# A change to a kernel

A Trainium2 kernel in raw Bass for eight cores. Each change is traced through the code before it is run; then its result is given, and at the end why.

## The inputs

From the reference program:

~~~python
kernel_name = 'mk_adaln_d1_jaxref_r8_8dbf39'
~~~

The reference program's inputs, by name, type and shape, before any split over the cores:

~~~text
L0_attn_x: float32 [8, 512, 128]
L0_attn_in_proj_w: float32 [256, 128]
L0_attn_in_proj_b: float32 [256]
L0_attn_conv_w: float32 [128, 1, 4]
L0_attn_conv_b: float32 [128]
L0_attn_A_log: float32 [128, 32]
L0_attn_B_w: float32 [32, 128]
L0_attn_B_b: float32 [32]
L0_attn_C_w: float32 [32, 128]
L0_attn_C_b: float32 [32]
L0_attn_dt_w: float32 [128, 128]
L0_attn_dt_b: float32 [128]
L0_attn_out_w: float32 [128, 128]
L0_attn_out_b: float32 [128]
L0_attn_ln_g: float32 [128]
L0_attn_ln_beta: float32 [128]
L0_ffn_Wg: float32 [128, 16]
L0_ffn_W1: float32 [16, 128, 256]
L0_ffn_b1: float32 [16, 256]
L0_ffn_W11: float32 [16, 128, 256]
L0_ffn_b11: float32 [16, 256]
L0_ffn_W2: float32 [16, 256, 128]
L0_ffn_b2: float32 [16, 128]
L0_ffn_Ws1: float32 [128, 512]
L0_ffn_bs1: float32 [512]
L0_ffn_Ws11: float32 [128, 512]
L0_ffn_bs11: float32 [512]
L0_ffn_Ws2: float32 [512, 128]
L0_ffn_bs2: float32 [128]
L0_c: float32 [8, 128]
L0_wmod: float32 [128, 768]
~~~

## The kernel

This version passes the check below. Parts that the changes do not touch are left out, as marked.

~~~python
from contextlib import ExitStack
import numpy as np
import concourse.bass as bass
from concourse import mybir
F32 = mybir.dt.float32
F32R = mybir.dt.float32r
ALU = mybir.AluOpType
ACT = mybir.ActivationFunctionType
AX = mybir.AxisListType
CORES = 8
T, D, N = 512, 128, 32
E, H, HS = 16, 256, 512
P = 128
TT = T // P
NB = 2
TB = T // NB
BT = TB // P
CHUNK = 64
KC = TB // CHUNK
DL = P // N
# ... lines 21 to 23 left out
SHARED = HS // H
NE = SHARED + E
MH = H // P
WE = 2 * H + MH * D + 2 * MH
# ... lines 28 to 31 left out
CONST = dict(ct=P, cols=16, ident=P, win=2 * D, wdt=D, wb=P, wc=P, alog_d=N, restart=TB, wout=D, wg=E,
             lng=D, lnb=D, order=E, ysel=2 * N - DL, sel=N, alog_t=TILES)
IN_B, CONV_W, CONV_B, B_B, C_B, DT_B, OUT_B, BS2 = 0, 2, 6, 7, 8, 9, 10, 11
SIZES = [6, 7, 7, 6, 6]
FIRST = [sum(SIZES[:i]) for i in range(len(SIZES))]
NG = len(SIZES)
GM = max(SIZES)
STEPS = NB * NG
NU = STEPS * KC
HALF = NU // NB
SEG = 2 * CHUNK + 1
BRING = CRING = 3
IRING = 2
SRING = 4
# ... lines 46 to 53 stand in the diff
    def __init__(self, eng, sem):
        self.eng, self.sem, self.n = eng, sem, 0
    def __call__(self, ins):
        ins.then_inc(self.sem, 1)
        self.n += 1
    def wait(self, but=0):
        self.eng.wait_ge(self.sem, self.n - but)
def schedule():
    def share(n, k):
        return range(-(-n * k // KC), -(-n * (k + 1) // KC))
    def sums(u):
        step, k = divmod(u, KC)
        out = []
        if k == 0 and step and step % NG == 0:
            out += [("ysum_last", u - 1)]
        elif k and step % NG == NG - 1:
            out += [("ysum_part", u - 1)]
# ... lines 71 to 77 stand in the diff
        if u < HALF:
            out += [("d", u), ("seed", u)]
        else:
            if x is not None:
                out += [("hid", x)] + [("h11", x + 1)] * (x + 1 < NE)
            out += [("seed", u)]
# ... lines 84 to 100 stand in the diff
        if k == 0:
            out += [("load_b", step + BRING - 1)] * (BRING <= step + BRING - 1 < STEPS)
        if k == KC - 1:
            out += [("load_c", step + CRING - 1)] * (CRING <= step + CRING - 1 < STEPS)
        if step + 1 < STEPS:
            n = SIZES[(step + 1) % NG]
            out += [("inv", (step + 1, j)) for j in (share(n, k) if step else range(n * max(k - 1, 0) // (KC - 1), n * k // (KC - 1)))]
        out += [("scan", u)]
        if u == 2:
            out += [("prod", 1)]
        if k == KC - 1 and u < HALF:
# ... lines 112 to 131 stand in the diff
            beside = beside + [("load_w", w)]
            w += 1
# ... lines 134 to 141 stand in the diff
        weights = [("load_w", w)] if w < NE else []
        w += len(weights)
        if v < len(first):
            items += unit(u, weights + first[v][0], None, first[v][1], [("norm2", 0)] * (v == 2))
        else:
            beside = list(weights)
# ... lines 148 to 156 stand in the diff
        items += m
# ... lines 158 to 164 stand in the diff
        if j == 3:
# ... lines 166 to 175 stand in the diff
    with ExitStack() as ctx:
        def sb(name, cols, dt=F32, parts=P):
            return ctx.enter_context(nc.sbuf_tensor(name, [parts, cols], dt))
        def bank(name, n=1):
            return ctx.enter_context(nc.psum_tensor(name, [P, 512 * n], F32))
# ... lines 181 to 193 left out
        wmod_sb, b2_sb = sb("wmod_sb", 6 * D), sb("b2_sb", D, F32, E)
        Wall = sb("WE", NE * WE)
        W = [Wall[:, k * WE:(k + 1) * WE] for k in range(NE)]
# ... lines 197 to 202 left out
        SA, CA, SB, CB, SAB = (mc[:, i:i + 1] for i in range(5))
        gab, sgn, mag = sb("gab", 2 * D), sb("sgn", 2 * D), sb("mag", 2 * D)
# ... lines 205 to 207 left out
        Xn, hT, hbT = sb("Xn", T), sb("hT", T), sb("hbT", T)
        XC = sb("XC", T + KW - 1)
        XS, ZG = sb("XS", T), sb("ZG", T)
# ... lines 211 to 216 left out
        SC = sb("SC", N)
        DD = [sb(f"DD{i}", GM * SEG) for i in range(2)]
        yg = sb("yg", TB)
        om, X2n = sb("om", TB), sb("X2n", TB)
        h2T = [sb(f"h2T{b}", TB) for b in range(NB)]
# ... lines 222 to 229 stand in the diff
        y_order = sb("y_order", P)
        h2H, h2L = sb("h2H", TB, F32R), sb("h2L", TB, F32R)
        W1H, W1L = ([sb(f"{n}{e}", 2 * H, F32R) for e in range(DEDICATED)] for n in ("W1H", "W1L"))
        with ExitStack() as ring:
            def rows_of(name, count):
                return [ring.enter_context(nc.sbuf_tensor(f"{name}{i}", [P, GM * TB], F32)) for i in range(count)]
            Bt, Ct, IV = rows_of("Bt", BRING), rows_of("Ct", CRING), rows_of("IV", IRING)
# ... lines 237 to 239 left out
        EB = [bank(f"e_{i}", 2) for i in range(2)]
        YSA = bank("y_sum")
        F0 = bank("f0")
        F12 = bank("f12", 2)
        F = [F0, F12[:, 0:512], F12[:, 512:1024]]
# ... lines 245 to 248 left out
        B0_PS = F[1][:, 0:SIZES[0] * CHUNK]
        XC_PARTS = [slice(0, TB + 2 * KW), slice(TB + 2 * KW, T)]
        O_PS = [F[0], EB[0][:, 0:512]]
        H2_PS = [F[1], EB[1][:, 0:512]]
        LG_PS = [F[2], EB[0][:, 512:1024]]
# ... lines 254 to 259 stand in the diff
            return u - (3 if u < HALF else 2)
        def h1_bank(x):
            return F[x % 2][:, :]
        def h11_bank(x):
# ... lines 264 to 276 stand in the diff
        b_loaded = [sem(f"b_loaded{i}") for i in range(BRING)]
        w_loaded = [sem(f"w_loaded{e}") for e in range(NE)]
        c_loaded = [sem(f"c_loaded{i}") for i in range(CRING)]
        g_loaded = [sem(f"g_loaded{i}") for i in range(GRING)]
        bc_stored = [sem(f"bc_stored{i}") for i in range(NB)]
        def s(name):
            return sems[name]
        def blk(t, b):
            return t[:, b * TB:(b + 1) * TB]
        def tiles(ap, w=D):
            return ap.rearrange("p (j d) -> p j d", d=w)
        def where(u):
            step, k = divmod(u, KC)
            b, g = divmod(step, NG)
            return step, k, b, FIRST[g], SIZES[g]
        def inverses_before(step):
            return 2 * SIZES[0] + sum(SIZES[j % NG] for j in range(step))
        def segs(t, n):
            return t[:, 0:n * SEG].rearrange("p (n e) -> p n e", e=SEG)
# ... lines 296 to 303 stand in the diff
                         ).then_inc(g_loaded[n % GRING], 16)
        block = ctx.enter_context(nc.Block())
        @block.sync
        def _(sp):
            def consts_in(a, z, done):
                sp.dma_start(cs[:, a:z], consts[:, a:z]).then_inc(s(done), 16)
            sp.dma_start(X[:, :], x).then_inc(s("ld_x"), 16)
            consts_in(at["ident"][0], at["wdt"][0], "ld_id")
            sp.wait_ge(s("ld_x"), 16)
# ... lines 313 to 318 stand in the diff
                r0 = b * 2 * N + row0 + n0
                src = BCD[r0:r0 + n, :].rearrange("n t -> (n t)")
                return sp.dma_start(tile[:, 0:n * TB], src.unsqueeze(0).broadcast_to([P, n * TB]))
            def store_rows(b):
                sp.wait_ge(s("bc_ready"), b + 1)
                sp.dma_start(BCD[b * 2 * N:(b + 1) * 2 * N, :], blk(BC, b)).then_inc(bc_stored[b], 16)
                sp.wait_ge(bc_stored[b], 16)
            def load_w(k):
                sp.dma_start(W[k], wexp[k]).then_inc(w_loaded[k], 16)
# ... lines 328 to 334 stand in the diff
                if what == "load_b":
                    sp.wait_ge(s("d_done"), KC * (i - BRING + 1))
                    rows(i, 0, Bt[i % BRING]).then_inc(b_loaded[i % BRING], 16)
                elif what == "load_c":
                    sp.wait_ge(s("ysum_done"), i - CRING + 1)
                    rows(i, N, Ct[i % CRING]).then_inc(c_loaded[i % CRING], 16)
                elif what == "store_rows":
                    store_rows(i)
                elif what == "load_w":
                    load_w(i)
# ... lines 345 to 357 stand in the diff
                    sp.dma_start(blk(out, i), blk(X2, i)).then_inc(s("stored"), 16)
            sp.wait_ge(s("stored"), 16 * NB)
        @block.gpsimd
        def _(pool):
            gp = nc.gpsimd
            own = Chain(pool, s("pool_own"))
            gp.memset(mexp[:, :], -0.5).then_inc(s("mexp_set"), 1)
            gp.memset(XC[:, :], 0.0).then_inc(s("xc_set"), 1)
            for t in bcols:
                gp.memset(t[:, :], 0.0).then_inc(s("bcols_ready"), 1)
            for t in DD:
                gp.memset(t[:, :], 0.0).then_inc(s("d_set"), 1)
            pool.wait_ge(s("d_set"), 2)
            for t in DD:
                gp.memset(segs(t, GM)[:, :, 0:1], HUGE).then_inc(s("d_set"), 1)
            pool.wait_ge(s("mexp_set"), 1)
            def inv_std(n, w):
                pool.wait_ge(s("var_ready"), n + 1)
                gp.tensor_tensor(rstd[:, 0:w], ve[:, 0:w], mexp[:, 0:w], ALU.pow).then_inc(s("rstd_ready"), 1)
            inv_std(0, TT)
            pool.wait_ge(s("ld_id"), 16)
            gp.tensor_copy(y_order[:, :].rearrange("p (g u l) -> p g u l", g=G, l=DL),
                           cst("ident").rearrange("p (u g l) -> p g u l", g=G, l=DL)).then_inc(s("order_ready"), 1)
            gp.tensor_tensor(bsel[:, :], cst("ident")[:, 0:NBIAS], cst("ident")[:, LOW:KB], ALU.add
                             ).then_inc(s("bsel_ready"), 1)
            for what, i in items:
# ... lines 384 to 390 stand in the diff
                                     ).then_inc(s("ub_done"), 1)
                    if i == 14:
                        own.wait()
                        gp.tensor_tensor(tiles(XG[:, :]), tiles(X[:, :]), gbias[:, :].unsqueeze(1).broadcast_to([P, TT, D]),
                                         ALU.add).then_inc(s("xg_done"), 1)
# ... lines 396 to 402 stand in the diff
                    pool.wait_ge(s("gab_in"), 2)
                    pool.wait_ge(s("ld_c2"), 32)
                    own(gp.tensor_scalar(sgn[:, :], gab[:, :], 0.0, 2.0, ALU.is_ge, ALU.mult))
                    own(gp.tensor_scalar(mag[:, :], mag[:, :], 0.25, None, ALU.max))
                    own.wait()
                    own(gp.tensor_scalar(sgn[:, :], sgn[:, :], -1.0, None, ALU.add))
                    own.wait()
                    own(gp.tensor_tensor(gab[:, :], sgn[:, :], mag[:, :], ALU.mult))
                    own.wait()
# ... lines 412 to 420 left out
                elif what == "mid1":
                    inv_std(1 + 2 * i, BT)
                elif what == "mid2":
                    inv_std(2 + 2 * i, BT)
                elif what == "lo" and i < DEDICATED:
# ... lines 426 to 446 stand in the diff
            ident = cst("ident")
            pe.wait_ge(s("sct_ready"), 1)
            pe.wait_ge(s("ld_m1"), 16)
            for m in range(2):
                last = mm(MOD_PS[:, m:m + 1], wmod_sb[:, m * D:(m + 1) * D], sct[:, 0:1], start=True, stop=True)
            last.then_inc(s("mod_ps"), 1)
            pe.wait_ge(s("ld_id"), 16)
            for j in range(TT):
                pe.wait_ge(s("xn_ready"), j + 1)
                tr(HT_PS[:, j * P:(j + 1) * P], Xn[:, j * P:(j + 1) * P], ident).then_inc(s("hT_ps"), 1)
            for n, r in enumerate(XC_PARTS):
                pe.wait_ge(s("hT_ready"), n + 1)
                mm(XC_PS[n][:, r], cst("win")[:, 0:D], hT[:, r], start=True, stop=True).then_inc(s("inp_ps"), 1)
            mm(Z_PS[:, :], cst("win")[:, D:2 * D], hT[:, :], start=True, stop=True).then_inc(s("inp_ps"), 1)
            pe.wait_ge(s("ld_c1"), 16)
            def steps(b):
# ... lines 463 to 465 left out
                cols = blk(XS, b)
                mm(BC_PS[b][0:N, :], cst("wb")[:, 0:N], cols, start=True, stop=True)
                mm(BC_PS[b][N:2 * N, :], cst("wc")[:, 0:N], cols, start=True, stop=True).then_inc(s("bc_ps"), 1)
                mm(DT_PS[b], cst("wdt"), cols, start=True, stop=True).then_inc(s("dt_ps"), 1)
# ... lines 470 to 479 left out
            pe.wait_ge(s("ld_m2"), 16)
# ... lines 481 to 486 left out
            pe.wait_ge(s("order_ready"), 1)
# ... lines 488 to 493 left out
            def first_layer(dst, x, c0):
                b, e = divmod(x, NE)
                to = [dst[:, m * TB:(m + 1) * TB] for m in range(MH)]
                if b == 0:
# ... lines 498 to 512 stand in the diff
                       start=m == 0, stop=False, skip_group_check=True)
                for m in range(MH):
                    last = mm(to[m], W[e][:, part[m]], h2T[b][:, :], start=False, stop=m == MH - 1, skip_group_check=True)
                return last
            def second(x):
                b, e = divmod(x, NE)
                if e == 0:
                    for j in range(BT):
                        mm(YACC[b][:, j * D:(j + 1) * D], col(BS2).broadcast_to([P, P]), ident, start=b > 0 and j == 0,
                           stop=False, skip_group_check=True)
# ... lines 523 to 536 stand in the diff
                    step, j = i
                    pe.wait_ge(s("prod_done"), KC * (step + 1))
                    if i == (0, 0):
                        pe.wait_ge(s("dtv_ready"), 2)
# ... lines 541 to 552 left out
                elif what == "res":
                    if i == 0:
                        pe.wait_ge(s("brows_ready"), 2)
                    else:
                        pe.wait_ge(s("prod_done"), NU - 1)
                    for j in range(BT):
                        cols = slice(j * P, (j + 1) * P)
                        mm(O_PS[i][:, cols], blk(hbT, i)[:, cols], ident, start=j == 0, stop=False, skip_group_check=True)
                elif what == "mid0":
                    pe.wait_ge(s("yg_done"), i + 1)
                    if i == 0:
                        pe.wait_ge(s("ld_c2"), 32)
                    for j in range(BT):
                        cols = slice(j * P, (j + 1) * P)
                        last = mm(O_PS[i][:, cols], yg[:, cols], cst("wout"), start=False, stop=j == BT - 1, skip_group_check=True)
                    last.then_inc(s("o_ps"), 1)
                elif what == "mid3":
                    pe.wait_ge(s("xn2_ready"), i + 1)
                    for j in range(BT):
# ... lines 572 to 593 stand in the diff
                    for layer in range(2):
                        last = tr(F[0][0:KB, layer * P:(layer + 1) * P], bcols[layer][:, :], ident)
                    last.then_inc(s("brows_ps"), 1)
                elif what == "h1":
# ... lines 598 to 604 stand in the diff
                        pe.wait_ge(s("a1_ready"), i - 1)
                    first_layer(h1_bank(i), i, 0).then_inc(s("h1_ps"), 1)
                elif what == "h11":
                    if i == 0:
                        pe.wait_ge(s("gT_ready"), 1)
                    elif i <= NE:
                        pe.wait_ge(s("hid_done"), i)
                    else:
                        if i == NE + 1:
                            pe.wait_ge(s("lg_read"), NB)
                        pe.wait_ge(s("hid_done"), i - 1)
                    first_layer(h11_bank(i), i, H).then_inc(s("h11_ps"), 1)
# ... lines 617 to 622 left out
        def _(act):
            A = nc.scalar.activation
            own = Chain(act, s("act_own"))
            a, z = at["ct"][0], at["ident"][0]
            act.dma_start(cs[:, a:z], consts[:, a:z]).then_inc(s("ld_ct"), 16)
            act.dma_start(wmod_sb[:, 0:2 * D], wmod[:, 0:2 * D]).then_inc(s("ld_m1"), 16)
            act.dma_start(wmod_sb[:, 2 * D:], wmod[:, 2 * D:]).then_inc(s("ld_m2"), 16)
            nc.scalar.preload_act_table_set("silu_and_others")
            act.wait_ge(s("ld_ct"), 16)
            A(sct[:, :], cst("ct"), ACT.Silu).then_inc(s("sct_ready"), 1)
            act.wait_ge(s("hT_ps"), TT)
            act.wait_ge(s("modc_ready"), 1)
            for r in XC_PARTS:
                A(hT[:, r], HT_PS[:, r], ACT.Identity, scale=CA, bias=SA).then_inc(s("hT_ready"), 1)
            act.wait_ge(s("xc_set"), 1)
            for n, r in enumerate(XC_PARTS):
                act.wait_ge(s("inp_ps"), n + 1)
                A(XC[:, XPAD + r.start:XPAD + r.stop], XC_PS[n][:, r], ACT.Identity, bias=col(IN_B)).then_inc(s("xc_ready"), 1)
            A(hbT[:, :], HT_PS[:, :], ACT.Identity, scale=CA, bias=SAB).then_inc(s("hT_ready"), 1)
            def xs(b):
                act.wait_ge(s("conv_done"), b + 1)
                A(blk(XS, b), blk(XS, b), ACT.Silu).then_inc(s("xs_ready"), 1)
            def soft(b):
                act.wait_ge(s("dtv_ready"), b + 1)
                A(blk(DT, b), blk(DT, b), ACT.Exp).then_inc(s("dte_ready"), 1)
                act.wait_ge(s("dte_ready"), b + 1)
                A(blk(DT, b), blk(DT, b), ACT.Ln, bias=1.0).then_inc(s("dtl_ready"), 1)
# ... lines 650 to 656 left out
            A(ZG[:, :], Z_PS[:, :], ACT.Silu, bias=col(IN_B + 1)).then_inc(s("z_ready"), 1)
# ... lines 658 to 662 left out
            own.wait()
            own(A(negA[:, :], absA[:, :], ACT.Identity, scale=-1.0))
            own.wait()
            for what, i in items:
                if what == "exp":
# ... lines 668 to 674 left out
                    for j in range(n):
                        last = A(eb(i)[:, j * SEG + 1:(j + 1) * SEG].rearrange("p (t w) -> p t w", w=2), c, ACT.Exp,
                                 scale=absA[:, n0 + j:n0 + j + 1])
# ... lines 678 to 685 left out
                elif what == "inv":
# ... lines 687 to 691 left out
                    A(IV[step % IRING][:, j * TB:(j + 1) * TB], blk(CC, b), ACT.Exp,
                      scale=negA[:, FIRST[g] + j:FIRST[g] + j + 1]).then_inc(s("inv_done"), 1)
                elif what == "soft":
                    soft(i)
                elif what == "mods":
                    act.wait_ge(s("modr_ps"), 1)
                    A(gab[:, :], MODR_PS[:, 0:2 * D], ACT.Identity).then_inc(s("gab_in"), 1)
                    A(mag[:, :], MODR_PS[:, 0:2 * D], ACT.Abs).then_inc(s("gab_in"), 1)
                    A(SB, MODC_PS[:, 0:1], ACT.Identity).then_inc(s("modb_ready"), 1)
                    A(CB, MODC_PS[:, 1:2], ACT.Identity, bias=1.0).then_inc(s("modb_ready"), 1)
                elif what == "sums":
                    ratios(i)
                elif what == "mid0" and i == 0:
                    nc.scalar.preload_act_table_set("exp_and_others")
# ... lines 706 to 714 stand in the diff
                        act.wait_ge(s("ysum_done"), STEPS)
                    nc.scalar.copy(W1H[i][:, :], W[i][:, 0:2 * H]).then_inc(s("hi_ready"), 1)
                elif what == "mid4":
                    act.wait_ge(s("lgd_ready"), i + 1)
                    A(ex[:, :], rp[:, :], ACT.Exp).then_inc(s("ex_ready"), 1)
                    if i:
                        nc.scalar.preload_act_table_set("silu_and_others")
                elif what == "gate_rows":
# ... lines 723 to 738 stand in the diff
                        last = nc.scalar.copy(brows[layer][0:KB, :], F[0][0:KB, layer * P:(layer + 1) * P])
                    last.then_inc(s("bhi_ready"), 1)
                elif what == "act1":
                    b, e = divmod(i, NE)
                    if i >= SRING:
                        act.wait_ge(s("hid_done"), i - SRING + 1)
                    act.wait_ge(s("h1_ps"), i + 1)
                    if b == 0:
                        A(S[i % SRING][:, :], h1_bank(i), ACT.Tanh, scale=0.5).then_inc(s("a1_ready"), 1)
                    else:
                        for m in range(MH):
                            last = A(S[i % SRING][:, m * TB:(m + 1) * TB], h1_bank(i)[:, m * TB:(m + 1) * TB], ACT.Silu,
                                     bias=W[e][:, WE_B1 + m:WE_B1 + m + 1])
                        last.then_inc(s("a1_ready"), 1)
        @block.vector
        def _(dve):
            V = nc.vector
            own = Chain(dve, s("dve_own"))
            def stats(src, n, w):
                for j in range(w):
                    own(V.bn_stats(st[:, 6 * j:6 * j + 6], src[:, j * P:(j + 1) * P]))
                own.wait()
                for j in range(w):
                    own(V.bn_aggr(mv[:, 2 * j:2 * j + 2], st[:, 6 * j:6 * j + 6]))
                own.wait()
                V.tensor_scalar(ve[:, 0:w], mv[:, 1:2 * w:2], EPS, None, ALU.add).then_inc(s("var_ready"), 1)
            dve.wait_ge(s("ld_x"), 16)
            stats(X, 0, TT)
            dve.wait_ge(s("rstd_ready"), 1)
            for j in range(TT):
                V.tensor_scalar(Xn[:, j * P:(j + 1) * P], X[:, j * P:(j + 1) * P], mv[:, 2 * j:2 * j + 1],
                                rstd[:, j:j + 1], ALU.subtract, ALU.mult).then_inc(s("xn_ready"), 1)
            dve.wait_ge(s("mod_ps"), 1)
            own(V.tensor_copy(mc[:, 0:2], MOD_PS[:, 0:2]))
            own.wait()
            own(V.tensor_scalar(CA, CA, 1.0, None, ALU.add))
            own(V.tensor_tensor(SAB, SA, col(OUT_B), ALU.add))
            own.wait()
# ... lines 777 to 779 left out
            dve.wait_ge(s("ld_c1"), 16)
            V.tensor_scalar(absA[:, :], cst("alog_d"), -5.0, 2.0, ALU.max, ALU.min).then_inc(s("abs_in"), 1)
            def conv(b):
# ... lines 783 to 786 left out
                for k in range(1, KW):
                    own.wait()
# ... lines 789 to 802 left out
            def sums(b):
# ... lines 804 to 806 left out
                own.wait()
                own(V.tensor_tensor_scan(c0, cst("restart"), dt, 0.0, ALU.mult, ALU.add))
                own.wait()
# ... lines 810 to 812 left out
                V.scalar_tensor_tensor(out=blk(U, b), in0=dt, scalar=-1.0 / LIMIT, in1=blk(XS, b),
                                       op0=ALU.mult, op1=ALU.mult).then_inc(s("u_ready"), 1)
# ... lines 815 to 819 left out
                V.scalar_tensor_tensor(out=ka[:, 1:KC], in0=c[:, 0:KC - 1, CHUNK - 1], scalar=-1.0,
                                       in1=c0[:, 1:KC, m], op0=ALU.mult, op1=ALU.subtract).then_inc(s("kap_ready"), 1)
# ... lines 822 to 831 left out
            def largest(best, src):
                own(V.tensor_reduce(best, e3(src), AX.X, ALU.max))
                own.wait()
            def first_largest(best, src, pick):
                own(V.tensor_tensor(e3(pick), e3(src), over_e(best), ALU.is_equal))
                own.wait()
                own(V.tensor_tensor(e3(pick), e3(pick), cst("order").unsqueeze(1).broadcast_to([P, BT, E]), ALU.mult))
                own.wait()
                own(V.tensor_reduce(place[:, :], e3(pick), AX.X, ALU.max))
                own.wait()
                own(V.tensor_tensor(e3(pick), e3(pick), over_e(place[:, :]), ALU.is_equal))
                own.wait()
            for what, i in items:
                if what == "ub" and i == 0:
                    dve.wait_ge(s("d_set"), 4)
# ... lines 847 to 849 left out
                    V.tensor_tensor(segs(DD[0], n)[:, :, 1:SEG:2], B0_PS.rearrange("p (n t) -> p n t", t=CHUNK),
                                    U[:, 0:CHUNK].unsqueeze(1).broadcast_to([P, n, CHUNK]), ALU.mult).then_inc(s("ub0_done"), 1)
                    dve.wait_ge(s("ub0_done"), 1)
                elif what == "seed":
                    step, k, b, n0, n = where(i)
                    dve.wait_ge(s("exp_done"), i + 1)
                    to = segs(eb(i), n)[:, :, 0]
                    if k:
                        if i == 1:
                            dve.wait_ge(s("r_ready"), 1)
                        own.wait()
# ... lines 861 to 867 left out
                elif what == "d":
# ... lines 869 to 873 left out
                    V.tensor_tensor(d, e, chunk(Bt[step % BRING], n, k) if i else d, ALU.mult).then_inc(s("d_done"), 1)
                elif what == "scan":
                    step, k, b, n0, n = where(i)
                    own.wait()
# ... lines 878 to 880 left out
                elif what == "save":
                    step, k, b, n0, n = where(i)
                    own.wait()
                    own(V.tensor_copy(SC[:, n0:n0 + n], segs(eb(i), n)[:, :, SEG - 1]))
                elif what == "prod":
                    step, k, b, n0, n = where(i)
                    dve.wait_ge(s("wc_done"), i + 1)
                    own.wait()
                    r = chunk(Ct[step % CRING], n, k)
                    V.tensor_tensor(r, segs(eb(i), n)[:, :, 2:SEG:2], r, ALU.mult).then_inc(s("prod_done"), 1)
# ... lines 891 to 893 left out
                    sums(i)
                elif what == "lo" and i >= DEDICATED:
                    dve.wait_ge(s("hi_ready"), i + 1)
                    V.tensor_tensor(W1L[i][:, :], W[i][:, 0:2 * H], W1H[i][:, :].bitcast(F32), ALU.subtract
# ... lines 898 to 903 stand in the diff
                    V.scalar_tensor_tensor(out=yg[:, :], in0=YSA[:, 0:TB], scalar=LIMIT, in1=blk(ZG, i),
                                           op0=ALU.mult, op1=ALU.mult).then_inc(s("yg_done"), 1)
                elif what == "mid1":
                    dve.wait_ge(s("o_ps"), i + 1)
# ... lines 908 to 913 left out
                elif what == "mid2":
                    own.wait()
                    dve.wait_ge(s("rstd_ready"), 2 + 2 * i)
# ... lines 917 to 921 left out
                    own.wait()
                    stats(blk(X2, i), 2 + 2 * i, BT)
                elif what == "norm2":
                    dve.wait_ge(s("rstd_ready"), 3 + 2 * i)
# ... lines 926 to 929 left out
                elif what == "mid4":
                    dve.wait_ge(s("lg_ps"), i + 1)
                    V.tensor_copy(lg[:, :], LG_PS[i][:, 0:BT * E]).then_inc(s("lg_read"), 1)
# ... lines 933 to 939 left out
                    own.wait()
# ... lines 941 to 943 left out
                    own.wait()
                elif what == "mid5":
                    dve.wait_ge(s("ex_ready"), i + 1)
                    own(V.tensor_tensor(ex[:, :], ex[:, :], pick1[:, :], ALU.mult))
                    own.wait()
                    own(V.tensor_reduce(gsum[:, :], e3(ex[:, :]), AX.X, ALU.add))
                    own.wait()
                    own(V.reciprocal(grec[:, :], gsum[:, :]))
                    own.wait()
                    V.tensor_tensor(e3(gt[:, :]), e3(ex[:, :]), over_e(grec[:, :]), ALU.mult).then_inc(s("gt_ready"), 1)
                elif what == "q":
                    dve.wait_ge(s("a1_ready"), i + 1)
                    V.scalar_tensor_tensor(out=S[i % SRING][:, :], in0=S[i % SRING][:, :], scalar=1.0, in1=h1_bank(i),
                                           op0=ALU.add, op1=ALU.mult).then_inc(s("q_done"), 1)
                elif what == "hid":
                    b, e = divmod(i, NE)
# ... lines 960 to 969 stand in the diff
                        V.scalar_tensor_tensor(out=HID[i % 2][:, :], in0=h11_bank(i), scalar=0.5, in1=S[i % SRING][:, :],
                                               op0=ALU.mult, op1=ALU.mult).then_inc(s("hid_done"), 1)
                    else:
                        for m in range(MH):
                            r = slice(m * TB, (m + 1) * TB)
                            last = V.scalar_tensor_tensor(out=HID[i % 2][:, r], in0=h11_bank(i)[:, r],
                                                          scalar=W[e][:, WE_B11 + m:WE_B11 + m + 1], in1=S[i % SRING][:, r],
                                                          op0=ALU.add, op1=ALU.mult)
                        last.then_inc(s("hid_done"), 1)
                elif what == "bias_low":
                    dve.wait_ge(s("bhi_ready"), 1)
# ... lines 981 to 989 stand in the diff
def kernel(**inputs):
    import concourse.bacc as bacc
    from concourse.bass_utils import run_bass_kernel_spmd
    arrays, shared = lay_out(inputs)
# ... lines 994 to 1003 left out
def lay_out(inputs):
# ... lines 1005 to 1013 left out
    cols = np.zeros((P, CONST["cols"]), np.float32)
# ... lines 1015 to 1017 left out
    cols[:, B_B] = np.tile(a("B_b"), DL)
    cols[:, C_B] = np.tile(a("C_b"), DL)
# ... lines 1020 to 1048 left out
~~~

## The check

Each version is built for the chip and then run in the instruction-level simulator with its race detector on. The run must end, and the outputs must be finite and agree with the reference within bounds. A version can fail by a data race, a semaphore race, a deadlock, NaN or inf, wrong values, a read of memory that it has not written, or a refusal by the build. The simulator fills memory that was never written with NaN and refuses most reads of bytes that still belong to an earlier tile.

## Change 1, to the kernel above

~~~diff
--- before.py
+++ after.py
@@ -46,8 +46,7 @@
 GRING = 4
 WE_B1, WE_B11 = WE - 2 * MH, WE - MH
 EARLY_W = 0
-DEDICATED, LOWS = 4, [0, 1, 2, 3, 6]
-GPE = 2
+DEDICATED, LOWS = 4, [0, 0, 0, 1, 3]
 NBIAS, LOW = NE * MH, 64
 KB = LOW + NBIAS
 class Chain:
@@ -71,7 +70,7 @@
         if step % NG:
             out += [("ysum", (step - 1, j)) for j in share(SIZES[(step - 1) % NG], k)]
         return out
-    def unit(u, beside=(), experts=None, late=(), before_d=()):
+    def unit(u, beside=(), experts=None, late=(), before_d=(), last=False):
         step, k = divmod(u, KC)
         x = experts
         out = []
@@ -84,17 +83,17 @@
         if u > 1:
             out += [("prod", 0 if u == 2 else u - 1), ("wc", u)]
         out += sums(u)
-        if x is not None:
+        if x is not None and not last:
             out += [("second", x)]
         if u >= HALF:
             out += list(before_d) + [("d", u)]
         ahead = u + (2 if u < HALF - 1 else 1)
         if ahead < NU and u != HALF - 2:
             out += [("exp", ahead)]
-        if u + 1 < NU:
+        if u + 1 < NU and u != 2:
             out += [("ub", u + 1)]
         if u == 1:
-            out += [("wc", 0), ("wc", 1)]
+            out += [("ub", 3), ("wc", 0), ("wc", 1)]
         out += list(beside)
         if x is not None:
             out += q(x + 2) * (x + 2 < NE) + h1(x + 4) * (x + 4 < NE)
@@ -112,20 +111,20 @@
             out += [("save", u)]
         return out + list(late)
     def h1(x):
-        return [("h1", x), ("act1", x)] + [("gate", x)] * (x >= NE)
+        return [("h1", x), ("act1", x)]
     def q(x):
         return [("q", x), ("gate", x)]
     def second_half(x):
         out = [("h11", x + 1)] * (NE + 1 < x + 1 < NB * NE) + [("hid", x)]
         if x + 2 < NB * NE:
             out += h1(x + 2)
-        out += [("second", x)]
-        e, wait = divmod(x - NE, 2)
-        return out + [("lo", DEDICATED + LOWS[-1] + e)] * (wait == 0 and e < NE - DEDICATED - LOWS[-1])
+        out += [("gate_t", 1)] * (x == NE + SHARED)
+        out += [("second", x)] + [("acc_from", 1)] * (x == NE + SHARED) + [("acc", x - 1)] * (x > NE + SHARED)
+        return out + [("lo", DEDICATED + LOWS[-1] + x - NE)] * (x - NE < NE - DEDICATED - LOWS[-1])
     items = [("exp", 0), ("ub", 0), ("steps", 1), ("exp", 1), ("ratios", 0)]
     w = EARLY_W
     for u in range(HALF):
-        beside = {0: [("inv0", 0), ("inv0", 1)], 1: [("inv0", 2)], 4: [("store_rows", 1), ("load_bias", 0)], 6: [("soft", 1)],
+        beside = {0: [("inv0", 0), ("inv0", 1), ("inv0", 2)], 4: [("store_rows", 1), ("load_bias", 0)], 6: [("soft", 1)],
                   7: [("sums", 1)], 8: [("mods", 0)], 9: [("guards", 0)], 10: [("bias", 0)], 12: [("brows", 0)],
                   14: [("bias_low", 0)], 16: [("res", 0)]}.get(u, [])
         if u >= 4 and w < NE:
@@ -134,8 +133,8 @@
         items += unit(u, beside)
     first = [([], [("gate_y", 0), ("mid0", 0)]),
              ([("warm", 6), ("mid1", 0)], [("mid2", 0), ("warm", 6)]),
-             ([("mid3", 0), ("h1", 0), ("h1", 1)], [("mid4", 0), ("act1", 0), ("act1", 1)]),
-             ([("mid5", 0)], [("h11", 0)] + q(0) + q(1) + h1(2) + h1(3) + [("gate_rows", 0)])]
+             ([("mid3", 0), ("logits", 0), ("h1", 0), ("h1", 1)], [("mid4", 0), ("act1", 0), ("act1", 1)]),
+             ([("mid5", 0), ("gate_t", 0)], [("h11", 0)] + q(0) + q(1) + h1(2) + h1(3) + [("gate_rows", 0)])]
     x, split = 0, 0
     for u in range(HALF, NU):
         v = u - HALF
@@ -148,9 +147,9 @@
             if v >= 8 and v % 3 == 0 and split < DEDICATED:
                 beside += [("hi", split), ("lo", split)]
                 split += 1
-            items += unit(u, beside, x)
+            items += unit(u, beside, x, last=u == NU - 1)
             x += 1
-    items += [("res", 1), ("prod", NU - 1), ("ysum_last", NU - 1), ("gate_y", 1)]
+    items += [("prod", NU - 1), ("ysum_last", NU - 1), ("gate_y", 1), ("res", 1), ("second", x - 1)]
     rest = [[("hid", y)] + [("h11", y + 1)] * (y + 1 < NE) + [("second", y)] for y in range(x, NE)]
     mids = [[("mid0", 1)], [("mid1", 1)], [("mid2", 1)], [("norm2", 1), ("mid3", 1)]]
     for j, m in enumerate(mids):
@@ -158,7 +157,7 @@
         if rest:
             items += rest.pop(0)
             if not rest:
-                items += [("warm", 5)]
+                items += [("warm", 6)]
         if j < 3:
             items += [("hi", e) for e in range(DEDICATED + 5 * j, min(DEDICATED + 5 * j + 5, NE))]
         items += [("lo", e) for e in range(DEDICATED + LOWS[j], DEDICATED + LOWS[j + 1])]
@@ -166,10 +165,10 @@
             items += [("low_h2", 1)]
     for r in rest:
         items += r
-    items += [("h1", NE), ("h1", NE + 1), ("h11", NE), ("h11", NE + 1), ("mid4", 1), ("act1", NE), ("act1", NE + 1), ("mid5", 1)]
+    items += [("h1", NE), ("logits", 1), ("h1", NE + 1), ("h11", NE), ("h11", NE + 1), ("mid4", 1), ("act1", NE), ("act1", NE + 1), ("mid5", 1)]
     for y in range(NE, NB * NE):
         items += second_half(y) + [("fin", 0)] * (y == NE + 1)
-    items += [("fin", 1)]
+    items += [("acc", NB * NE - 1), ("fin", 1)]
     return items
 def build(nc, x, consts, wmod, wexp, b2, out):
     items = schedule()
@@ -222,8 +221,8 @@
         lg, pick1, pick2, rp, ex, gt = (sb(n, BT * E) for n in ("lg", "pick1", "pick2", "rp", "ex", "gt"))
         top, top2, place, gsum, grec = (sb(n, BT) for n in ("top", "top2", "place", "gsum", "grec"))
         gT = [sb(f"gT{b}", TB, F32, E) for b in range(NB)]
-        GRall = sb("GR", GRING * TB)
-        GR = [GRall[:, i * TB:(i + 1) * TB] for i in range(GRING)]
+        GR = [sb(f"GR{i}", TB)[:, :] for i in range(GRING)]
+        acc = sb("acc", TB)
         S = [sb(f"S{i}", MH * TB) for i in range(SRING)]
         HID = [sb(f"HID{i}", MH * TB) for i in range(2)]
         fy = sb("fy", TB)
@@ -254,6 +253,7 @@
         GT_PS = [F[2], EB[1][:, 0:512]]
         WARM_PS = F[2][:, 0:TB]
         YACC = [YSA[:, TB:2 * TB], EB[1][:, 512:512 + TB]]
+        Y_PS = [EB[0][:, 0:TB], YSA[:, 0:TB]]
         def eb(u):
             return [EB[0], EB[1], F12][u % 3] if u < HALF else EB[u % 2]
         def eb_before(u):
@@ -264,13 +264,13 @@
             b, e = divmod(x, NE)
             return [F[2][:, :], EB[0][:, 512:1024]][e % 2 if b else 0]
         BCD = nc.dram_tensor("bc_rows", (NB * 2 * N, TB), F32).ap()
-        GD = nc.dram_tensor("gate_rows", (NB * E, TB), F32).ap()
-        names = """ld_x ld_ct ld_id ld_c1 ld_c2 ld_m1 ld_m2 dve_own act_own mexp_set d_set xc_set var_ready rstd_ready
+        GD = nc.dram_tensor("gate_rows", (E, TB), F32).ap()
+        names = """b_first c_first ld_x ld_ct ld_id ld_c1 ld_c2 ld_m1 ld_m2 dve_own act_own mexp_set d_set xc_set var_ready rstd_ready
             xn_ready xg_done sct_ready mod_ps modr_ps modc_ready hT_ps hT_ready inp_ps xc_ready z_ready
             conv_done xs_ready dt_ps bc_ps dtv_ready dte_ready dtl_ready bc_ready c_ready u_ready kap_ready r_ready
             abs_in abs_ready exp_done inv_done ub_done wc_done d_done prod_done ysum_done yg_done
             o_ps x2_ready xn2_ready h2T_ps h2T_ready lg_ps lg_read lgd_ready ex_ready gt_ready gT_ps gT_ready gd_stored
-            h1_ps h11_ps a1_ready sg_ready gr_ps gr_ready q_done hid_done second_done out_ready stored order_ready
+            h1_ps h11_ps a1_ready sg_ready acc_done b2_ps acc_set q_done hid_done second_done out_ready stored order_ready
             bcols_ready bsel_ready brows_ps bhi_ready brows_ready
             bias_in gab_in modb_ready pool_own b0_ps ub0_done h2H_ready h2L_ready hi_ready lo_ready lod_ready""".split()
         sems = {n: sem(n) for n in names}
@@ -296,8 +296,7 @@
         def chunk(t, n, k):
             return t[:, 0:n * TB].rearrange("p (n t) -> p n t", t=TB)[:, :, k * CHUNK:(k + 1) * CHUNK]
         def gate_row(eng, x):
-            b, e = divmod(x, NE)
-            n = b * E + e - SHARED
+            n = x - SHARED
             if n >= GRING:
                 eng.wait_ge(s("sg_ready"), n - GRING + 1)
             eng.dma_start(GR[n % GRING], GD[n:n + 1, :].broadcast_to([P, TB])
@@ -313,6 +312,10 @@
             consts_in(at["wdt"][0], at["wout"][0], "ld_c1")
             consts_in(at["wout"][0], loaded, "ld_c2")
             sp.dma_start(b2_sb[:, :], b2).then_inc(s("ld_c2"), 16)
+            def first_rows(row0, tile, part):
+                n, cols = SIZES[0], slice(part * 2 * CHUNK, (part + 1) * 2 * CHUNK)
+                return sp.dma_start(tile[:, 0:n * TB].rearrange("p (n t) -> p n t", t=TB)[:, :, cols],
+                                    BCD[row0:row0 + n, cols].unsqueeze(0).broadcast_to([P, n, 2 * CHUNK]))
             def rows(step, row0, tile):
                 b, g = divmod(step, NG)
                 n0, n = FIRST[g], SIZES[g]
@@ -328,7 +331,10 @@
             for k in range(EARLY_W):
                 load_w(k)
             store_rows(0)
-            for i in range(BRING):
+            for part in range(2):
+                first_rows(0, Bt[0], part).then_inc(b_loaded[0] if part else s("b_first"), 16)
+                first_rows(N, Ct[0], part).then_inc(c_loaded[0] if part else s("c_first"), 16)
+            for i in range(1, BRING):
                 rows(i, 0, Bt[i]).then_inc(b_loaded[i], 16)
                 rows(i, N, Ct[i]).then_inc(c_loaded[i], 16)
             for what, i in items:
@@ -345,13 +351,7 @@
                 elif what == "load_bias":
                     sp.dma_start(bias_sb[:, :].rearrange("p (e b) -> p e b", e=NE),
                                  wexp[:, :, WE_B1:WE].rearrange("e p b -> p e b")).then_inc(s("bias_in"), 16)
-                elif what == "mid5" and i:
-                    sp.wait_ge(s("gT_ready"), 2)
-                    sp.dma_start(GD[E:2 * E, :], gT[1][:, :]).then_inc(s("gd_stored"), 16)
-                    sp.wait_ge(s("gd_stored"), 32)
-                    for e in range(SHARED + GPE, SHARED + GRING):
-                        gate_row(sp, NE + e)
-                elif what == "gate" and SHARED <= i % NE < NE - GRING:
+                elif what == "gate" and SHARED <= i < NE - GRING:
                     gate_row(sp, i + GRING)
                 elif what == "fin":
                     sp.wait_ge(s("out_ready"), i + 1)
@@ -384,7 +384,10 @@
                 if what == "ub" and i:
                     step, k, b, n0, n = where(i)
                     pool.wait_ge(s("u_ready"), b + 1)
-                    pool.wait_ge(b_loaded[step % BRING], 16 * (step // BRING + 1))
+                    if i == 1:
+                        pool.wait_ge(s("b_first"), 16)
+                    else:
+                        pool.wait_ge(b_loaded[step % BRING], 16 * (step // BRING + 1))
                     r = chunk(Bt[step % BRING], n, k)
                     u = U[:, b * TB + k * CHUNK:b * TB + (k + 1) * CHUNK]
                     gp.tensor_tensor(r, r, u.unsqueeze(1).broadcast_to([P, n, CHUNK]), ALU.mult
@@ -396,7 +399,10 @@
                 elif what == "wc":
                     step, k, b, n0, n = where(i)
                     pool.wait_ge(s("inv_done"), (i + 1) * SIZES[0] if i < 2 else inverses_before(step + 1))
-                    pool.wait_ge(c_loaded[step % CRING], 16 * (step // CRING + 1))
+                    if i < 2:
+                        pool.wait_ge(s("c_first"), 16)
+                    else:
+                        pool.wait_ge(c_loaded[step % CRING], 16 * (step // CRING + 1))
                     r = chunk(Ct[step % CRING], n, k)
                     gp.tensor_tensor(r, r, chunk(IV[step % IRING], n, k), ALU.mult).then_inc(s("wc_done"), 1)
                 elif what == "guards":
@@ -426,21 +432,13 @@
                     pool.wait_ge(s("hi_ready"), i + 1)
                     gp.tensor_tensor(W1L[i][:, :], W[i][:, 0:2 * H], W1H[i][:, :].bitcast(F32), ALU.subtract
                                      ).then_inc(s("lo_ready"), 1)
-                elif what == "gate":
-                    b, e = divmod(i, NE)
-                    if e >= SHARED:
-                        n = b * E + e - SHARED
-                        t = tiles(S[i % SRING][:, :], TB)
-                        if b:
-                            pool.wait_ge(s("a1_ready"), i + 1)
-                        else:
-                            pool.wait_ge(s("q_done"), i + 1)
-                        if E <= n < E + GPE:
-                            pool.wait_ge(s("gr_ready"), 1)
-                        else:
-                            pool.wait_ge(g_loaded[n % GRING], 16 * (n // GRING + (0 if b and n % GRING < GPE else 1)))
-                        gp.tensor_tensor(t, t, GR[n % GRING].unsqueeze(1).broadcast_to([P, MH, TB]), ALU.mult
-                                         ).then_inc(s("sg_ready"), 1)
+                elif what == "gate" and i >= SHARED:
+                    n = i - SHARED
+                    t = tiles(S[i % SRING][:, :], TB)
+                    pool.wait_ge(s("q_done"), i + 1)
+                    pool.wait_ge(g_loaded[n % GRING], 16 * (n // GRING + 1))
+                    gp.tensor_tensor(t, t, GR[n % GRING].unsqueeze(1).broadcast_to([P, MH, TB]), ALU.mult
+                                     ).then_inc(s("sg_ready"), 1)
         @block.tensor
         def _(pe):
             mm, tr = nc.tensor.matmul, nc.tensor.transpose
@@ -498,15 +496,17 @@
                     pe.wait_ge(w_loaded[e], 16)
                 part = [slice(c0 + m * P, c0 + (m + 1) * P) for m in range(MH)]
                 if b:
-                    pe.wait_ge(s("h2L_ready"), 1)
                     if e < DEDICATED:
                         pe.wait_ge(s("lo_ready"), e + 1)
                     else:
                         pe.wait_ge(s("lod_ready"), e - DEDICATED + 1)
                     for m in range(MH):
-                        mm(to[m], W1H[e][:, part[m]], h2H[:, :], start=True, stop=False)
-                        mm(to[m], W1H[e][:, part[m]], h2L[:, :], start=False, stop=False)
-                        last = mm(to[m], W1L[e][:, part[m]], h2H[:, :], start=False, stop=True)
+                        mm(to[m], W1H[e][:, part[m]], h2H[:, :], start=m == 0, stop=False, skip_group_check=True)
+                        mm(to[m], W1L[e][:, part[m]], h2H[:, :], start=False, stop=False, skip_group_check=True)
+                    if x == NE:
+                        pe.wait_ge(s("h2L_ready"), 1)
+                    for m in range(MH):
+                        last = mm(to[m], W1H[e][:, part[m]], h2L[:, :], start=False, stop=m == MH - 1, skip_group_check=True)
                     return last
                 for m in range(MH):
                     mm(to[m], brows[1 if c0 else 0][0:KB, :], bsel[0:KB, e * MH + m:e * MH + m + 1].broadcast_to([KB, TB]),
@@ -523,14 +523,21 @@
                 if e == SHARED:
                     pe.wait_ge(s("gT_ready"), b + 1)
                     for j in range(BT):
-                        mm(YACC[b][:, j * D:(j + 1) * D], gT[b][:, j * P:(j + 1) * P], b2_sb[:, :], start=False, stop=False,
-                           skip_group_check=True)
+                        last = mm(YACC[b][:, j * D:(j + 1) * D], gT[b][:, j * P:(j + 1) * P], b2_sb[:, :], start=False,
+                                  stop=b > 0 and j == BT - 1, skip_group_check=True)
+                    last.then_inc(s("b2_ps"), 1)
+                alone = b > 0 and e >= SHARED
+                to = Y_PS[e % 2] if alone else YACC[b]
+                if alone and e < SHARED + 2:
+                    pe.wait_ge(s("out_ready"), 1)
+                elif alone:
+                    pe.wait_ge(s("acc_done"), BT * (e - SHARED - 1))
                 pe.wait_ge(s("hid_done"), x + 1)
                 for m in range(MH):
                     for j in range(BT):
-                        last = mm(YACC[b][:, j * D:(j + 1) * D], HID[x % 2][:, m * TB + j * P:m * TB + (j + 1) * P],
-                                  W[e][:, 2 * H + m * D:2 * H + (m + 1) * D], start=False,
-                                  stop=e == NE - 1 and m == MH - 1, skip_group_check=True)
+                        last = mm(to[:, j * D:(j + 1) * D], HID[x % 2][:, m * TB + j * P:m * TB + (j + 1) * P],
+                                  W[e][:, 2 * H + m * D:2 * H + (m + 1) * D], start=alone and m == 0 and j == 0,
+                                  stop=(alone or e == NE - 1) and m == MH - 1, skip_group_check=True)
                 last.then_inc(s("second_done"), 1)
             for what, i in items:
                 if what == "ysum":
@@ -572,22 +579,21 @@
                         cols = slice(j * P, (j + 1) * P)
                         last = tr(H2_PS[i][:, cols], X2n[:, cols], ident)
                     last.then_inc(s("h2T_ps"), 1)
+                    if i:
+                        for _ in range(4):
+                            mm(WARM_PS, ident, blk(hbT, 1), start=True, stop=True)
+                        pe.wait_ge(s("h2H_ready"), 1)
+                elif what == "logits":
                     pe.wait_ge(s("h2T_ready"), i + 1)
                     for j in range(BT):
                         last = mm(LG_PS[i][:, j * E:(j + 1) * E], h2T[i][:, j * P:(j + 1) * P], cst("wg"),
                                   start=True, stop=True)
                     last.then_inc(s("lg_ps"), 1)
-                elif what == "mid5":
+                elif what == "gate_t":
                     pe.wait_ge(s("gt_ready"), i + 1)
                     for j in range(BT):
                         last = tr(GT_PS[i][0:E, TB + j * P:TB + (j + 1) * P], gt[:, j * E:(j + 1) * E], ident)
                     last.then_inc(s("gT_ps"), 1)
-                    if i:
-                        pe.wait_ge(s("gT_ready"), i + 1)
-                        for e in range(GPE):
-                            last = mm(O_PS[i][:, e * TB:(e + 1) * TB], ident[0:E, e:e + 1].broadcast_to([E, P]),
-                                      gT[i][:, :], start=True, stop=True)
-                        last.then_inc(s("gr_ps"), 1)
                 elif what == "brows":
                     pe.wait_ge(s("bcols_ready"), 6)
                     pe.wait_ge(s("modb_ready"), 2)
@@ -598,7 +604,8 @@
                     if i == 0:
                         pe.wait_ge(s("brows_ready"), 2)
                         pe.wait_ge(s("bsel_ready"), 1)
-                    pe.wait_ge(s("h2T_ready"), i // NE + 1)
+                    if i < NE:
+                        pe.wait_ge(s("h2T_ready"), 1)
                     if 2 <= i < NE + 2:
                         pe.wait_ge(s("q_done"), min(i - 1, NE))
                     elif i >= 2:
@@ -706,9 +713,9 @@
                 elif what == "mid3":
                     act.wait_ge(s("modb_ready"), 2)
                     act.wait_ge(s("h2T_ps"), i + 1)
-                    A(h2T[i][:, :], H2_PS[i][:, 0:TB], ACT.Identity, scale=CB, bias=SB).then_inc(s("h2T_ready"), 1)
                     if i:
                         A(h2H[:, :], H2_PS[i][:, 0:TB], ACT.Identity, scale=CB, bias=SB).then_inc(s("h2H_ready"), 1)
+                    A(h2T[i][:, :], H2_PS[i][:, 0:TB], ACT.Identity, scale=CB, bias=SB).then_inc(s("h2T_ready"), 1)
                 elif what == "hi":
                     if i == DEDICATED:
                         act.wait_ge(s("prod_done"), NU)
@@ -723,16 +730,15 @@
                     act.wait_ge(s("gd_stored"), 16)
                     for e in range(SHARED, SHARED + GRING):
                         gate_row(act, e)
-                elif what == "mid5":
+                elif what == "gate_t":
                     act.wait_ge(s("gT_ps"), i + 1)
                     nc.scalar.copy(gT[i][:, :], GT_PS[i][0:E, TB:2 * TB]).then_inc(s("gT_ready"), 1)
                     if i == 0:
                         act.wait_ge(s("gT_ready"), 1)
-                        act.dma_start(GD[0:E, :], gT[0][:, :]).then_inc(s("gd_stored"), 16)
-                    if i:
-                        act.wait_ge(s("sg_ready"), E)
-                        act.wait_ge(s("gr_ps"), 1)
-                        nc.scalar.copy(GRall[:, 0:GPE * TB], O_PS[i][:, 0:GPE * TB]).then_inc(s("gr_ready"), 1)
+                        act.dma_start(GD[:, :], gT[0][:, :]).then_inc(s("gd_stored"), 16)
+                elif what == "acc_from":
+                    act.wait_ge(s("b2_ps"), 2)
+                    nc.scalar.copy(acc[:, :], YACC[i]).then_inc(s("acc_set"), 1)
                 elif what == "brows":
                     act.wait_ge(s("brows_ps"), 1)
                     for layer in range(2):
@@ -898,6 +904,7 @@
                                     ).then_inc(s("lod_ready"), 1)
                 elif what == "low_h2":
                     dve.wait_ge(s("h2H_ready"), 1)
+                    dve.wait_ge(s("h2T_ready"), 2)
                     V.tensor_tensor(h2L[:, :], h2T[i][:, :], h2H[:, :].bitcast(F32), ALU.subtract).then_inc(s("h2L_ready"), 1)
                 elif what == "gate_y":
                     dve.wait_ge(s("ysum_done"), NG * (i + 1))
@@ -960,10 +967,10 @@
                     if i >= 2:
                         dve.wait_ge(s("second_done"), i - 1)
                     dve.wait_ge(s("h11_ps"), i + 1)
-                    if e >= SHARED:
-                        dve.wait_ge(s("sg_ready"), b * E + e - SHARED + 1)
-                    elif b:
+                    if b:
                         dve.wait_ge(s("a1_ready"), i + 1)
+                    elif e >= SHARED:
+                        dve.wait_ge(s("sg_ready"), e - SHARED + 1)
                     else:
                         dve.wait_ge(s("q_done"), i + 1)
                     if b == 0:
@@ -981,9 +988,26 @@
                     for layer in range(2):
                         V.tensor_tensor(brows[layer][LOW:KB, :], F[0][LOW:KB, layer * P:(layer + 1) * P],
                                         brows[layer][LOW:KB, :].bitcast(F32), ALU.subtract).then_inc(s("brows_ready"), 1)
+                elif what == "acc":
+                    e = i - NE
+                    dve.wait_ge(s("second_done"), i + 1)
+                    if e == SHARED:
+                        dve.wait_ge(s("gt_ready"), 2)
+                        dve.wait_ge(s("acc_set"), 1)
+                    else:
+                        dve.wait_ge(s("acc_done"), BT * (e - SHARED))
+                    for j in range(BT):
+                        r = slice(j * D, (j + 1) * D)
+                        V.scalar_tensor_tensor(out=acc[:, r], in0=Y_PS[e % 2][:, r],
+                                               scalar=gt[:, j * E + e - SHARED:j * E + e - SHARED + 1],
+                                               in1=acc[:, r], op0=ALU.mult, op1=ALU.add
+                                               ).then_inc(s("acc_done"), 1)
                 elif what == "fin":
                     dve.wait_ge(s("second_done"), NE * (i + 1))
-                    own(V.tensor_tensor(tiles(fy[:, :]), tiles(YACC[i]), gab[:, D:2 * D].unsqueeze(1).broadcast_to([P, BT, D]),
+                    if i:
+                        dve.wait_ge(s("acc_done"), BT * E)
+                    y = acc[:, :] if i else YACC[0]
+                    own(V.tensor_tensor(tiles(fy[:, :]), tiles(y), gab[:, D:2 * D].unsqueeze(1).broadcast_to([P, BT, D]),
                                         ALU.mult))
                     own.wait()
                     V.tensor_tensor(blk(X2, i), fy[:, :], blk(X2, i), ALU.add).then_inc(s("out_ready"), 1)
~~~

### Trace

1. The hunks, in order.
- LOWS becomes [0, 0, 0, 1, 3]; GPE goes.
- unit gains `last`, which drops `("second", x)`; ("ub", 3) moves into unit 1.
- h1 loses its gates; second_half gains gate_t, acc_from, acc and a denser lo.
- inv0 2 moves to unit 0; logits and gate_t become items of their own.
- After the last unit: prod, ysum_last, gate_y 1, res 1, second x-1.
- warm 6; final acc.
- GR becomes four tensors; acc (256 columns) is added; Y_PS = EB[0][:, 0:256] and YSA[:, 0:256]; GD shrinks to E rows.
- Semaphores b_first, c_first, acc_done, b2_ps, acc_set are new; gr_ps and gr_ready go.
- Split first loads of Bt[0] and Ct[0]; Pool waits follow them.
- Pool gate only for block 0.
- first_layer reordered for block 1; second writes Y_PS for routed experts of block 1.
- mid3 gets warm matmuls and an h2H wait; h2H is written before h2T.
- gate_t and acc_from on ACT; acc and fin on DVE.

2. Constants: TB=256, KC=4, NG=5, STEPS=10, NU=40, HALF=20, SHARED=2, NE=18, MH=2, BT=2.
Lows: j=2 gives lo 4, j=3 gives lo 5 and 6, then second_half gives lo 7+x-18 for x-18<11, so 7 to 17. All 14 appear, ascending, and lod_ready counts match `e - DEDICATED + 1`. h1 with e=7 is listed at x=NE+5, while lo 7 is at x=NE. Hi 4 to 17 is listed by j=2. No cycle.

3. Split loads. `first_rows` part 0 fills columns 0:128 and raises b_first; part 1 fills 128:256 and raises b_loaded[0]. ub 1 reads 64:128 after b_first 16; ub 2 and 3 read 128:256 after b_loaded[0] 16. wc 0 and 1 read columns 0:128 after c_first.
Step 3 in Bt[0] waits b_loaded[0]>=32, which is part 1 plus one load. Can that load overwrite unfinished part 0? It waits d_done 4, and d 1 needs ub 1, which needs b_first. Closed; each semaphore has one DMA in flight.

4. Pool order: ub 1, 2, 3, wc 0, wc 1, wc 2. Counts of ub_done and wc_done remain in index order. inv0 2 now precedes wc 0 in the list; wc 2 needs 12+6=18 inverses, which three inv0 items can give. The body of inv0 is left out, so its internal waits are not judged.

5. Block 0 gating. n=x-2 runs 0 to 15; `g_loaded` asks 16*(n//4+1), and reloads wait sg_ready n-3. gate_t 0 stores GD, and gate_rows waits gd_stored 16. In the second half no gate item remains, and hid takes `a1_ready` instead of sg_ready, so S is ungated and the gate must come later, in acc.

6. acc. It multiplies Y_PS by `gt[:, j * E + e - SHARED...]`: token j*128+p is partition p of Y_PS columns j*D. That is the layout gate_t transposes, so the gate index is right. Operands are one PSUM tensor, an fp32 scalar column and an SBUF tensor, a form the PSUM rules permit.
Initial value: PE b=1 puts BS2, experts 0 and 1, then gT times b2 into YACC[1]; b2_ps reaches 2; ACT copies to acc and raises acc_set. acc e=2 waits that.
Count: acc NE+2 to NE+16 from second_half, plus NE+17 at the end; 16*2=32=`BT * E`, which fin 1 waits for.

7. Y_PS reuse. e=2 and 3 wait out_ready 1, so YACC[0] in the YSA bank has been read by fin 0 before `start` clears that bank. e=4 waits acc_done 2 (acc e=2), e=5 waits 4, and e=17 waits 28 (acc e=15). start only at m=0, j=0: j=1 finds clear bits and overwrites, m=1 adds. Is there a cycle? second(e=4) needs acc(e=2), listed at second_half(e=3). Closed. EB[0] bank 0 (Y_PS) and bank 1 (h11) differ, and gate_t 1 uses EB[1] bank 0 while YACC[1] is bank 1.

8. first_layer for block 1. start at m=0 clears the bank, m=1 overwrites its own columns, and later products add. h2H is waited in PE mid3 1, h2L at x=NE for both h1 and h11, and W1H is implied by lo. F[0] is free at q_done 17, F[1] at 18.
The warm matmuls in mid3 1 write F[2], the h11 bank. Experts run over v=4 to 19, so x=16 at the end and rest holds y=16 and 17, popped at j=0 and j=1; second 17 waits hid_done 18 on PE earlier. Closed.

9. The tail after unit 39. It was res 1, prod 39, ysum_last, gate_y 1, with second 15 inside unit 39. It is now prod 39, ysum_last, gate_y 1, res 1, second 15.
res 1 writes EB[0] bank 0; its last user was u=38, and `prod_done` NU-1=39 covers that. Closed.
second 15 writes `YACC[0]` = YSA[:, 256:512]. gate_y 1 on DVE reads `in0=YSA[:, 0:TB]`. YSA is one 512-column fp32 tensor, hence one bank, on the same partitions.
Which wait holds PE until DVE has read? second 15 has b=0, e=15: no SHARED wait, alone is false, and only `pe.wait_ge(s("hid_done"), x + 1)` = 16 remains. hid 15 is on DVE in unit 39, before prod 39 and gate_y 1, so 16 does not imply gate_y. res 1 waits only prod_done 39. The first PE wait on yg_done is `("mid0", 1)`, listed after second 15.

10. Is there an ordering the other way? gate_y waits ysum_done 10, raised by ysum_last, which PE issues before second 15. So the DVE read starts after ysum_last, and PE at that moment has only four short res matmul operands or fewer (BT=2) before second 15. Neither waits for the other. Disjoint columns do not help: the Trainium skill's PSUM page says two engines on one bank and 32-partition quadrant at once collide, reads against TensorE writes included, whichever columns they touch.
Before the change, PE ran second 15 ahead of ysum_last, and second 16 stood behind mid0 1, whose `yg_done` wait of 2 covered the read. gate_y 0 is safe too: no expert writes YACC[0] until v=4, after mid0 0.

11. Remaining places. fin 0 reads YACC[0] after second_done 18, and the next YSA write waits out_ready. low_h2 now waits h2T_ready 2 because h2T is written after h2H. logits waits h2T_ready itself. Tail HID: hid 16 waits second_done 15, and second 14 is the 15th; hid 17 waits 16, and second 15 precedes it. No deadlock.

12. Weighing. Counts, gating arithmetic and new semaphores close. One fault is open: the PE write of second 15 and the DVE read of gate_y 1 share the YSA bank with nothing between them, and the schedule puts them side by side. The bytes are disjoint, so the values would be right if the bank clash were not caught; that is the remaining doubt. The forecast is a data race of the PSUM bank kind.

Verdict before the run: it fails with a data race (chance of passing: 27 in 100).

### Result

The version failed with a data race.

~~~text
PsumBankConflict: PSUM bank conflict (core 0): DVE READ(y_sum) and the earlier PE WRITE(y_sum) both use PSUM bank 4, partitions 0-31, and nothing orders them: the earlier instruction is PE instruction #360 and engine DVE is only synchronized with PE instructions through #354.
Prior Instruction I-1039 :  PE Matmult out=[dt.float32@y_sum_set+384:[[512, 128], [1, 128]]] in=[dt.float32@WE_set+12220:[[13896, 128], [1, 128]], dt.float32@HID1_set+384:[[512, 128], [1, 128]]] start_tensor_calc=False stop_tensor_calc=False tile_size=(128, 128) tile_position=(0, 0)  update:S[second_done]++1
Current Instruction I-2953 : DVE TensorScalarPtr wait:S[ysum_done]>=10 out=[dt.float32@yg_set:[[256, 128], [1, 256]]] in=[dt.float32@y_sum_set:[[512, 128], [1, 256]], 10, dt.float32@ZG_set+256:[[512, 128], [1, 256]]] op0=AluOpType.mult reverse0=False op1=AluOpType.mult reverse1=False apply_transpose=False is_tensor_scalar_addr=False is_scalar_tensor_tensor=True is_tensor_tensor_scan=False negate_second_output=False  update:S[yg_done]++1
~~~

## Trying a fix

Step 9 of the trace found this. In the message, y_sum+384 is column 128 of `YACC[0]`, and WE+12220 is 15*772+512+128, expert 15, so PE #360 is the last matmul of second 15. DVE I-2953 is gate_y 1, which waits only for `ysum_done` 10 and is covered through #354. A repair must put second 15 behind `yg_done` 2.

~~~diff
--- before.py
+++ after.py
@@ -150,7 +150,7 @@
             items += unit(u, beside, x, last=u == NU - 1)
             x += 1
-    items += [("prod", NU - 1), ("ysum_last", NU - 1), ("gate_y", 1), ("res", 1), ("second", x - 1)]
+    items += [("prod", NU - 1), ("ysum_last", NU - 1), ("gate_y", 1), ("res", 1)]
     rest = [[("hid", y)] + [("h11", y + 1)] * (y + 1 < NE) + [("second", y)] for y in range(x, NE)]
-    mids = [[("mid0", 1)], [("mid1", 1)], [("mid2", 1)], [("norm2", 1), ("mid3", 1)]]
+    mids = [[("mid0", 1), ("second", x - 1)], [("mid1", 1)], [("mid2", 1)], [("norm2", 1), ("mid3", 1)]]
     for j, m in enumerate(mids):
         items += m
~~~

PE passes the `yg_done` wait of mid0 1 before second 15, so the DVE read has ended. The order 15, 16, 17 of `second_done` stays: hid 16 needs only second 14, and hid 17 comes after second 15 in the list. No cycle arises, since gate_y 1 needs only ysum_last. The remaining risk is a second fault hidden in block 1, whose `Y_PS`, `acc` and `first_layer` code had not yet been reached, or in left-out lines. Chance of passing: 80 in 100.

The patched version passed the check.

The run confirms that the patch removes the bank conflict in the simulator; it was not run on a chip. It cures the fault by a wait already in mid0 1. Given up is second 15's overlap with the wait for gate_y 1. "A repair must put second 15 behind `yg_done` 2" is too strong: before `ysum_last` also orders it. "hid 16 needs only second 14" leaves out its waits on `h11_ps` and `sg_ready`.

## Why change 1 failed

The rule is in the message and on the Trainium skill's PSUM page: two engines on one bank and 32-partition quadrant collide, even at disjoint columns. Before the change, second 15 preceded ysum_last on PE, so the wait on `ysum_done` covered it. A chip would be harmed if the two overlapped: the page reports `PSUM_COLLISION` and wrong read data. Not run on a chip.

The trace in hindsight. The forecast was right, and step 9 decided it by asking which wait holds PE back; step 10 tested the other direction. Step 9's "The first PE wait on yg_done" is inexact: mid0 0 waits on it earlier, for 1, and mid0 1 is the first wait for 2. Step 10's "four" matmuls are two, one for each j below BT.

Step 4 rested on the left-out `inv0` body and said so.

The result settles step 12's doubt whether a clash at disjoint bytes would be caught. The later places in step 11 are supported by the pass of the patched version, in the simulator only.

To carry over. When a matmul item is moved past another engine's read of the same PSUM bank and quadrant, find either a wait on the PE queue, before the matmul's new place, that covers the read, or a wait of the reader that covers the matmul; different columns of the bank do not separate them.
